# A change to a kernel

A Trainium2 kernel in raw Bass. Each change is traced through the code before it is run; then its result is given, and at the end why.

## The inputs

From the reference program:

~~~python
kernel_name = 'mk_prb_d2_jaxref_r8_5363b2'
~~~

The reference program's inputs, by name, type and shape:

~~~text
L0_attn_x: float32 [4, 512, 256]
L0_attn_Wq: float32 [2048, 256]
L0_attn_Wkv: float32 [256, 256]
L0_attn_Wkvh: float32 [32, 256]
L0_attn_Wg: float32 [32, 256]
L0_attn_Wout: float32 [256, 2048]
L0_ffn_gate: float32 [256, 32]
L0_ffn_gate_up_proj: float32 [32, 256, 192]
L0_ffn_down_proj: float32 [32, 96, 256]
L1_attn_Wq: float32 [256, 256]
L1_attn_bq: float32 [256]
L1_attn_Wk: float32 [256, 64]
L1_attn_bk: float32 [64]
L1_attn_Wv: float32 [256, 64]
L1_attn_bv: float32 [64]
L1_attn_Wo: float32 [64, 256]
L1_attn_bo: float32 [256]
L1_ffn_norm_w: float32 [256]
L1_ffn_gate_w: float32 [32, 256]
L1_ffn_w13: float32 [32, 256, 256]
L1_ffn_w2: float32 [32, 128, 256]
L1_ffn_shared_gate_w: float32 [256, 128]
L1_ffn_shared_up_w: float32 [256, 128]
L1_ffn_shared_down_w: float32 [128, 256]
~~~

## The kernel

This version passes the check below. Parts that the changes do not touch are left out, as marked.

~~~python
from contextlib import ExitStack, contextmanager
import numpy as np
import concourse.bass as bass
import concourse.mybir as mybir
F32 = mybir.dt.float32
F32R = mybir.dt.float32r
BF16 = mybir.dt.bfloat16
I32 = mybir.dt.int32
U32 = mybir.dt.uint32
ALU = mybir.AluOpType
ACT = mybir.ActivationFunctionType
AX = mybir.AxisListType
P = 128
BATCH, SEQ, EMB = 4, 512, 256
TOKENS = BATCH * SEQ
TILES = TOKENS // P
ROWS = SEQ // P
KC = EMB // P
EXPERTS, TOPK = 32, 4
SLOT_TILES = 96
SLOTS = SLOT_TILES * P
USED_TILES = (TOKENS * TOPK + EXPERTS * (P - 1)) // P
UNROLL = 4
STEPS = 8
# ... lines 25 to 30 stand in the diff
GROUPS1 = 4
MASKED = -1e30
PARTS_AT, W_PARTS_AT = 1024, 2 * KC * SEQ
# ... lines 34 to 40 stand in the diff
    for n, w in _CONST.items():
        if n == name:
# ... lines 43 to 48 left out
def make_buffers(nc, ctx):
    s = Buffers()
    def sb(name, shape, dt=F32):
        t = ctx.enter_context(nc.sbuf_tensor(name, shape, dt))
        return t
    s.const = sb("const", [P, CONST_W])
    s.identb = sb("identb", [P, P], BF16)
    s.maskb = sb("maskb", [P, P], BF16)
# ... lines 57 to 63 stand in the diff
    big_a_at = nc.sbuf_base
    s.big_a = sb("big_a", [P, 80 * 256])
    s.parts = nc.alloc_sbuf_tensor_at("parts", [P, PARTS_W], F32R, offset=big_a_at + 4 * PARTS_AT)
    s.parts1 = nc.alloc_sbuf_tensor_at("parts1", [P, 8 * SEQ], F32R, offset=big_a_at + 4 * 2 * SEQ)
    s.big_b = sb("big_b", [P, 32 * 256])
    probs_at = nc.sbuf_base
    s.probs = sb("probs", [P, 2, 1280])
# ... lines 71 to 75 left out
    s.wq = sb("wq", [P, 2, KC, P])
# ... lines 77 to 79 left out
    s.kh = sb("kh", [P, TILES, 2 * H0])
    s.weight = sb("weight", [P, TILES, TOPK])
# ... lines 82 to 87 stand in the diff
    s.rsum = sb("rsum", [P, 2, ROWS])
    s.stats = sb("stats", [P, TILES, 6])
    s.meanvar = sb("meanvar", [P, TILES, 2])
    s.rstd = sb("rstd", [P, TILES])
    s.ps = [ctx.enter_context(nc.psum_tensor(f"bank{i}", [P, 512], F32)) for i in range(8)]
# ... lines 93 to 105 left out
    s.gath = [s.big_a[:, at:at + UNROLL * EMB].rearrange("p (j e) -> p j e", j=UNROLL) for at in (0, 64 * 256)]
    return s
@contextmanager
def signals(nc, tag):
    made = []
    def sem(name):
        made.append(nc.alloc_semaphore(name=f"{name}_{tag}"))
        return made[-1]
# ... lines 114 to 116 left out
class Link:
    def __init__(self, eng, sem):
        self.eng, self.sem, self.n = eng, sem, 0
    def __call__(self, ins):
        self.n += 1
        ins.then_inc(self.sem, 1)
        self.eng.wait_ge(self.sem, self.n)
# ... lines 124 to 133 stand in the diff
        x_ins = [x_in] + [sem(f"x_in0_{i}") for i in range(1, 4)]
        block = ctx.enter_context(nc.Block())
        @block.sync
        def _(sp):
            xv = d["x"].rearrange("(t p) e -> p t e", p=P)
            sp.dma_start(s.x[:, 0:4], xv[:, 0:4]).then_inc(x_ins[0], 16)
            small = const_at("cos0")[0]
            sp.dma_start(s.const[:, 0:small], d["const"][:, 0:small]).then_inc(const_in, 16)
            for c in range(1, 4):
                sp.dma_start(s.x[:, 4 * c:4 * c + 4], xv[:, 4 * c:4 * c + 4]).then_inc(x_ins[c], 16)
            sp.dma_start(wcat, d["wcat0"].rearrange("(k p) n -> p k n", p=P)).then_inc(w_in, 16)
# ... lines 145 to 155 stand in the diff
        @block.vector
        def _(dve):
            def statistics(c):
# ... lines 159 to 161 left out
                for t in range(4 * c, 4 * c + 4):
                    dve.wait_ge(stat, t + 1)
                    nc.vector.bn_aggr(s.meanvar[:, t, :], s.stats[:, t, :]).then_inc(aggr, 1)
                dve.wait_ge(aggr, 4 * c + 4)
                nc.vector.tensor_scalar(s.rstd[:, 4 * c:4 * c + 4], s.meanvar[:, 4 * c:4 * c + 4, 1], 1e-5, None,
                                        ALU.add).then_inc(var_ready, 1)
            def normalise(c):
                dve.wait_ge(std_ready, c + 1)
                rstd = s.rstd[:, 4 * c:4 * c + 4]
# ... lines 171 to 177 stand in the diff
                statistics(c)
                normalise(c - 1)
            dve.wait_ge(const_in, 16)
            nc.vector.tensor_copy(s.identb[:], s.c("ident")).then_inc(cast, 1)
            nc.vector.tensor_copy(s.maskb[:], s.c("mask")).then_inc(cast, 1)
            nc.vector.tensor_copy(s.beforeb[:], s.c("before")).then_inc(cast, 1)
            nc.vector.tensor_copy(s.onesb[:], s.c("ones")).then_inc(cast, 1)
# ... lines 185 to 192 left out
        def _(act):
            for c in range(4):
                act.wait_ge(var_ready, c + 1)
                rstd = s.rstd[:, 4 * c:4 * c + 4]
                nc.scalar.activation(rstd, rstd, ACT.Sqrt).then_inc(std_ready, 1)
            for g in range(TILES // 4 * KC):
                act.wait_ge(turned, g + 1)
                nc.scalar.activation(s.xnT[:, g % KC, g // KC * 512:(g // KC + 1) * 512], s.ps[g % 4][:, :],
                                     ACT.Copy).then_inc(xnT_ready, 1)
            for g in range(TILES // 2):
                act.wait_ge(proj_done, 2 * g + 2)
                src = s.ps[4 + g % 4][:, 0:2 * PROJ0].rearrange("p (t n) -> p t n", t=2)
                nc.scalar.activation(s.vp[:, 2 * g:2 * g + 2, :], src[:, :, PV0:PV0 + D0], ACT.Copy).then_inc(vp_out, 1)
        @block.tensor
        def _(pe):
# ... lines 208 to 235 left out
GAIN_AT, PROJ_AT, ROUTE_AT = 0, 4096, 5120
# ... lines 237 to 240 left out
    at = TAIL1
# ... lines 242 to 248 left out
    at = 0
# ... lines 250 to 253 left out
    nw, gate, sg, su, sd = views
# ... lines 255 to 258 left out
    at = b % 2 * 4 * SEQ
    return [s.parts1[:, at + i * SEQ:at + (i + 1) * SEQ] for i in range(4)]
def route_block(nc, s, d, layer, xs_zeroed=None):
    n = TILES * EXPERTS
    at = ROUTE_AT
# ... lines 264 to 272 left out
    picked = [te(scratch()) for _ in range(TOPK)]
# ... lines 274 to 276 left out
    top, arg, argf = tk(scratch(TILES * 8)), tk(scratch(TILES * 8).bitcast(U32)), tk(scratch(TILES * 8))
    slot_f, shifted_top = scratch(TOPK * TILES), tk(scratch(TOPK * TILES))
# ... lines 279 to 281 left out
    tile_col = scratch(1)
    assert at <= 48 * 256
    def over_experts(a):
        return a.unsqueeze(2).to_broadcast([P, TILES, EXPERTS])
# ... lines 286 to 292 stand in the diff
        proj, gate = kg[:, :, 0:2 * H0], kg[:, :, 2 * H0:4 * H0]
        mag, logf, soft, cum = (te(s.big_a[:, GAIN_AT + i * ng:GAIN_AT + (i + 1) * ng]) for i in range(4))
        khT = s.probs[0:H0, :, :].rearrange("p a n -> p (a n)")[:, 0:TOKENS]
# ... lines 296 to 298 left out
    else:
        _, _, sg, su, sd = shared_weights(s)
# ... lines 301 to 308 left out
    with signals(nc, f"r{layer}") as sem, ExitStack() as ctx:
        row_read = sem("row_read")
        dlink, top_ready, weights_exp, many_ready, counted, ranked = map(
            sem, ("dlink", "top", "weights_exp", "many", "counted", "ranked"))
        ntile_ready, ends_done, col_ready, row_done, slots_done = map(sem, ("ntile", "ends", "col", "row", "slots"))
        logf_ready, soft_ready, summed, exp_ready, gained, kh_ready, kh_turned, khT_ready, kh_out = map(
            sem, ("logf", "soft", "summed", "expcum", "gained", "kh", "kh_turned", "khT", "kh_out"))
        alink, kp_done, kp_out, kp_ready = map(sem, ("alink", "kp_done", "kp_out", "kp_ready"))
        projected, taken, gated, silu_done, hid_ready, down_done, x_added = map(
            sem, ("projected", "taken", "gated", "silu", "hid", "down", "x_added"))
# ... lines 319 to 324 stand in the diff
            def _(sp):
                gu, dn = d["gu1"].rearrange("(k p) n -> p k n", p=P), d["dn1"]
                sp.dma_start(s.dn1[:, EARLY_DN1:], dn[:, EARLY_DN1:]).then_inc(early_in, 16)
                sp.dma_start(s.gu1[:, 1, EARLY_GU1:], gu[:, 1, EARLY_GU1:]).then_inc(early_in, 16)
                for b in range(BATCH):
                    q_hi, q_lo, k_hi, k_lo = (a.bitcast(F32) for a in parts1(s, b))
                    stack = d["stack1"][b]
                    sp.wait_ge(high_ready, 2 * b + 2)
                    sp.dma_start(stack[0, :, 0], q_hi).then_inc(stored[b % 2], 16)
                    sp.dma_start(stack[2, :, 0], q_hi).then_inc(stored[b % 2], 16)
                    sp.dma_start(stack[0, :, 1], k_hi).then_inc(stored[b % 2], 16)
                    sp.dma_start(stack[1, :, 1], k_hi).then_inc(stored[b % 2], 16)
                    sp.wait_ge(low_ready, 2 * b + 2)
                    sp.dma_start(stack[1, :, 0], q_lo).then_inc(stored[b % 2], 16)
                    sp.dma_start(stack[2, :, 1], k_lo).then_inc(stored[b % 2], 16)
                for i in range(2):
                    sp.wait_ge(stored[i], 16 * 6 * BATCH // 2)
                sp.wait_ge(early_in, 32)
        if layer == 0:
            @block.sync
            def _(sp):
# ... lines 346 to 352 stand in the diff
                h = D0 // 2
# ... lines 354 to 362 left out
            else:
                def split_low(b):
# ... lines 365 to 368 left out
                    nc.gpsimd.tensor_tensor(q_lo, q_full, q_hi.bitcast(F32), ALU.subtract).then_inc(low_ready, 1)
# ... lines 370 to 375 stand in the diff
                    split_low(b)
                for k in range(TOPK):
                    pool.wait_ge(moved[k], 16 * EARLY_TILES)
        @block.scalar
        def _(act):
# ... lines 381 to 400 left out
            else:
                def split_high(b):
                    q_hi, _, k_hi, _ = parts1(s, b)
# ... lines 404 to 419 left out
        def _(pe):
# ... lines 421 to 431 left out
            def ends():
                pe.wait_ge(ntile_ready, 1)
                nc.tensor.matmul(ENDS[:, :], ntile, s.c("before")[0:EXPERTS, 0:2 * EXPERTS],
# ... lines 435 to 441 stand in the diff
                    return a.rearrange("p (b i h) -> p b i h", b=BATCH, i=ROWS)
# ... lines 443 to 447 left out
                        mm = nc.tensor.matmul(SUMS[step][:, at + j * w:at + ROWS * w], s.c("ones"),
                                              flat[:, at:at + (ROWS - j) * w], start=False,
                                              stop=b == BATCH - 1 and j == ROWS - 1)
                mm.then_inc(summed, 1)
# ... lines 452 to 468 left out
                        mm = nc.tensor.transpose(s.ps[4 + c][0:H0, i * P:(i + 1) * P], s.kh[:, 4 * c + i, 0:H0], s.c("ident"))
# ... lines 470 to 517 left out
        def _(dve):
# ... lines 519 to 559 left out
            for k in range(TOPK):
                ins = v.tensor_tensor(onehot[k], over_tiles(s.c("iota")), over_experts(argf[:, :, k]), ALU.is_equal)
                if k % 2:
                    link(ins)
                    ins = v.tensor_tensor(pair[k // 2], onehot[k - 1], onehot[k], ALU.add)
# ... lines 565 to 570 stand in the diff
            if layer == 1:
                take(0)
# ... lines 573 to 589 left out
            link(v.tensor_scalar(ended, ENDS[:, 1:EXPERTS + 1], s.c("index"), None, ALU.is_le))
# ... lines 591 to 604 left out
            link(ins)
            slots = slot_f.rearrange("p (k t) -> p k t", k=TOPK)
# ... lines 607 to 616 stand in the diff
                hidden(b - 1)
                take(b)
# ... lines 619 to 624 stand in the diff
        nc.gpsimd.indirect_dma_start(
            out=d["xs"], out_offset=bass.IndirectOffsetOnAxis(ap=slot[:, k, t:t + 1], axis=0),
            in_=s.xn[:, t, :], in_offset=None, bounds_check=SLOTS - 1, oob_is_err=False,
        ).then_inc(scattered[k], 16)
ROW_AT = [0, P, 3 * P, 6 * P]
# ... lines 630 to 642 left out
QUERY_TERMS = [(k, wp, xp) for k in range(KC) for wp, xp in ((0, 0), (0, 1), (1, 0))]
LAST_BANKS = (5, 3, 4, 0)
def attention_block0(nc, s, d, rows, extra):
# ... lines 646 to 664 left out
    with signals(nc, f"a{rows[0]}") as sem, ExitStack() as ctx:
# ... lines 666 to 668 left out
        turned, out_a, weighted, o_ready = map(sem, ("turned", "outa", "weighted", "o_ready"))
        wout_done, x_added = map(sem, ("wout_done", "x_added"))
        w_in = [sem(f"wq_in{i}") for i in range(2)]
        kh_in = [sem(f"kh_in{i}") for i in range(2)]
        gathered = [sem(f"gathered{i}") for i in range(UNROLL)]
        gu_in, stat, aggr = map(sem, ("gu_in", "stat", "aggr"))
        block = ctx.enter_context(nc.Block())
        @block.sync
        def _(sp):
            wq = d["wq0"].rearrange("(h k p) n -> p h k n", k=KC, p=P)
            for u in range(NU):
                bi, h, par = u // H0, u % H0, u % 2
                if u >= 2:
                    sp.wait_ge(wlow, u - 1)
                sp.dma_start(s.wq[:, par], wq[:, h]).then_inc(w_in[par], 16)
                if u >= 2:
                    sp.wait_ge(k_ready, u - 1)
                b = rows[bi]
                sp.dma_start(s.khb[:, par], d["khT"][h:h + 1, b * SEQ:(b + 1) * SEQ].to_broadcast([P, SEQ])
                             ).then_inc(kh_in[par], 16)
            if extra == "scatter":
                sp.wait_ge(q_done, NU)
                sp.wait_ge(wout_done, ROWS * (len(rows) - 1))
                sp.dma_start(s.gu0, d["gu0"].rearrange("(k p) n -> p k n", p=P)).then_inc(gu_in, 16)
                sp.wait_ge(gu_in, 16)
# ... lines 694 to 911 left out
        def _(act):
# ... lines 913 to 932 left out
            def outs(u):
# ... lines 934 to 936 left out
                for j in TURN_ORDER:
# ... lines 938 to 940 left out
                    nc.scalar.activation(s.probsT[:, COL_AT[j]:COL_AT[j] + w], s.ps[bank][:, at:at + w], ACT.Copy,
                                         scale=s.kh[:, rows[bi] * ROWS + j, H0 + h:H0 + h + 1]).then_inc(out_a, 1)
# ... lines 943 to 962 left out
def expert_block(nc, s, d, layer):
# ... lines 964 to 970 stand in the diff
                       for i in range(3))
# ... lines 972 to 1001 stand in the diff
            def read_expert(i):
                pe.reg_load(expert[i % (LAG + 3)], s.tile_expert[0:1, i:i + 1])
            def expert_of(i):
                return pe.snap(expert[i % (LAG + 3)], min_val=0, max_val=EXPERTS - 1)
            def turn_rows(i, k):
                if k == 0:
                    pe.wait_ge(x_in[i % UNROLL], 16 * (i // UNROLL + 1))
# ... lines 1009 to 1027 left out
                nc.tensor.transpose(s.ps[4 + i % 2][0:inter, 0:P], hid[:, i % 2, :], s.c("ident")).then_inc(hid_turned, 1)
# ... lines 1029 to 1055 left out
        def _(act):
            def gate(i):
                act.wait_ge(gu_done, i + 1)
                if i >= 2:
                    act.wait_ge(hid_ready, i - 1)
                nc.scalar.activation(silu[:, i % 2, :], s.ps[2 + i % 2][:, 0:inter], ACT.Silu).then_inc(silu_done, 1)
            def out(i):
                j = i % UNROLL
# ... lines 1064 to 1079 stand in the diff
            def rowsT_out(i):
                dve.wait_ge(turned, i + 1)
                if i >= 2:
                    dve.wait_ge(gu_done, i - 1)
                v.tensor_copy(rowsT[:, i % 2, :], s.ps[i % 2][:, 0:EMB]).then_inc(rowsT_ready, 1)
            def hidden(i):
                dve.wait_ge(silu_done, i + 1)
                if i >= 2:
                    dve.wait_ge(hid_turned, i - 1)
                v.tensor_tensor(hid[:, i % 2, :], silu[:, i % 2, :], s.ps[2 + i % 2][:, inter:W], ALU.mult).then_inc(hid_ready, 1)
            def hidT_out(i):
                dve.wait_ge(hid_turned, i + 1)
# ... lines 1092 to 1104 stand in the diff
    return [a.rearrange("p (i n) -> p i n", i=ROWS) for a in (s.qT[:, 0], s.qT[:, 1], s.kT[:, 0], s.kT[:, 1])]
def norm_block1(nc, s, d):
    xn1 = s.big_a[:, 0:TILES * EMB].rearrange("p (t e) -> p t e", t=TILES)
    xfT = s.big_b[:, 0:KC * TOKENS].rearrange("p (k n) -> p k n", k=KC)
    nw, gate, sg, su, sd = shared_weights(s)
    rms = s.kh[:, 0, 0:TILES]
# ... lines 1111 to 1113 left out
    with signals(nc, "n1") as sem, ExitStack() as ctx:
        w_in, attn_in, var_ready, std_ready, rstd_ready, xn_ready = map(
            sem, ("w_in", "attn_in", "var", "std", "rstd", "xn"))
# ... lines 1117 to 1120 left out
        block = ctx.enter_context(nc.Block())
        @block.sync
        def _(sp):
            def kchunks(a):
                return a.rearrange("(k p) n -> p k n", p=P)
            def load(name, src, k=None):
                dst = attn1_view(s, name)
                sp.dma_start(dst if k is None else dst.rearrange("p (k n) -> p k n", k=k), src).then_inc(attn_in, 16)
# ... lines 1129 to 1145 left out
        def _(pool):
            add = nc.gpsimd.tensor_tensor
            link = Link(pool, plink)
            pool.wait_ge(attn_in, 16 * 10)
            link(add(wqs, raw_q[:, :, 0], raw_q[:, :, 1], ALU.add))
            link(add(wqs, wqs, raw_q[:, :, 2], ALU.add))
            link(add(wqs, wqs, raw_q[:, :, 3], ALU.add))
            link(add(bqs, bq[:, 0:1], bq[:, 1:2], ALU.add))
            link(add(bqs, bqs, bq[:, 2:3], ALU.add))
            link(add(bqs, bqs, bq[:, 3:4], ALU.add))
            for c in range(4):
                pool.wait_ge(xn_ready, 4 * c + 4)
                tiles = slice(4 * c, 4 * c + 4)
                link(add(s.x[:, tiles], s.x[:, tiles], xn1[:, tiles], ALU.add))
        @block.vector
        def _(dve):
# ... lines 1162 to 1165 left out
            v.reciprocal(s.rstd[:], s.rstd[:]).then_inc(rstd_ready, 1)
# ... lines 1167 to 1169 left out
            v.tensor_scalar(rms, rms, 1e-6, None, ALU.add).then_inc(ms_ready, 1)
            for t in range(TILES):
                v.tensor_scalar(xn1[:, t, :], s.x[:, t, :], s.meanvar[:, t, 0:1], s.rstd[:, t:t + 1],
                                ALU.subtract, ALU.mult).then_inc(xn_ready, 1)
            dve.wait_ge(rms_std, 1)
            v.reciprocal(rms, rms).then_inc(rms_ready, 1)
            dve.wait_ge(rms_ready, 1)
# ... lines 1177 to 1183 stand in the diff
        @block.scalar
        def _(act):
            a = nc.scalar.activation
            act.wait_ge(var_ready, 1)
            a(s.rstd[:], s.rstd[:], ACT.Sqrt).then_inc(std_ready, 1)
            act.wait_ge(ms_ready, 1)
            a(rms, rms, ACT.Sqrt).then_inc(rms_std, 1)
            for dst, turned, out in ((s.xnT, turned_n, xnT_ready), (xfT, turned_f, xfT_ready)):
                for g in range(TILES // 4 * KC):
                    act.wait_ge(turned, g + 1)
                    a(dst[:, g % KC, g // KC * 512:(g // KC + 1) * 512], s.ps[g % 4][:, :], ACT.Copy).then_inc(out, 1)
        @block.tensor
        def _(pe):
            def logits(c):
# ... lines 1198 to 1221 left out
def attention_block1(nc, s, d):
# ... lines 1223 to 1232 left out
    with signals(nc, "c") as sem, ExitStack() as ctx:
        scored, maxed, shift_ready, producted, score_ready, exped = map(
            sem, ("scored", "maxed", "shift", "producted", "score", "exped"))
        weighted, head_out, summed, recip_ready, normed, wo_done, x_added = map(
# ... lines 1237 to 1243 stand in the diff
            gu, dn = d["gu1"].rearrange("(k p) n -> p k n", p=P), d["dn1"]
            def load_stack(u):
                b, h = divmod(u, H1)
                for part in range(3):
                    sp.dma_start(s.stacks[part * HP1:(part + 1) * HP1, u % STACKS1].bitcast(F32),
                                 d["stack1"][b, part, h * HP1:(h + 1) * HP1].rearrange("l a n -> l (a n)")
                                 ).then_inc(stack_in[u % STACKS1], 16)
# ... lines 1251 to 1256 stand in the diff
                    z = a + EARLY_GU1 // 8
                    sp.dma_start(s.gu1[:, :, a:z], gu[:, :, a:z]).then_inc(w_in, 16)
                    sp.dma_start(s.gu1[:, 0, EARLY_GU1 + a:EARLY_GU1 + z], gu[:, 0, EARLY_GU1 + a:EARLY_GU1 + z]
                                 ).then_inc(w_in, 16)
                elif u < 12:
                    a = (u - 8) * EARLY_DN1 // 4
                    z = a + EARLY_DN1 // 4
                    sp.dma_start(s.dn1[:, a:z], dn[:, a:z]).then_inc(w_in, 16)
                if u + STACKS1 < NU:
                    sp.wait_ge(producted, u + 1)
                    load_stack(u + STACKS1)
# ... lines 1268 to 1273 stand in the diff
                for t, k in late[len(late) * u // NU:len(late) * (u + 1) // NU]:
                    scatter_tile(nc, s, d, 1, t, moved, (k,))
            for k in range(TOPK):
                pool.wait_ge(moved[k], 16 * (TILES - EARLY_TILES))
        @block.tensor
        def _(pe):
# ... lines 1280 to 1282 left out
            def mask(bank, at, w, stop, transposed):
# ... lines 1284 to 1394 left out
            v.tensor_copy(s.onesr[:], s.c("ones")).then_inc(ones_ready, 1)
# ... lines 1396 to 1403 left out
        def _(act):
            def exps(u):
                for n, (bank, tiles) in enumerate(SCORES1_T):
                    at, w = PROBS1_AT[n], sum(ROWS - j for j, _ in tiles) * P
                    act.wait_ge(score_ready, len(SCORES1_T) * u + n + 1)
                    if n == 0 and u >= 2:
                        act.wait_ge(weighted, u - 1)
                    nc.scalar.activation(probsT[u % 2][:, at:at + w], s.ps[bank][:, 0:w], ACT.Exp).then_inc(exped, 1)
            def head_of(u):
                b, h = divmod(u, H1)
                lanes = slice(h * HP1, (h + 1) * HP1)
                act.wait_ge(weighted, u + 1)
                if b >= 2 and h == 0:
                    act.wait_ge(wo_done, 2 * (b - 1))
                nc.scalar.activation(heads[b % 2][lanes], HEAD_BANK[lanes, :], ACT.Copy).then_inc(head_out, 1)
            for u in range(NU):
                exps(u)
# ... lines 1421 to 1457 stand in the diff
MAXED1 = {0: 1, 1: 3, 2: 4}
# ... lines 1459 to 1462 left out
def constants():
    i = np.arange(P)
    c = np.zeros((P, CONST_W), np.float32)
    def put(name, v):
        a, b = const_at(name)
        c[:, a:b] = v
    put("ident", np.eye(P))
    put("before", i[:, None] < i[None, :])
    put("upto", i[:, None] <= i[None, :])
    put("ones", 1.0)
# ... lines 1473 to 1478 stand in the diff
    put("cos0", np.tile(np.cos(ang), (2, 1)))
    put("sin0", np.concatenate([np.sin(ang), -np.sin(ang)]))
# ... lines 1481 to 1485 left out
    return c, np.concatenate(rotate1, axis=1).astype(np.float32)
def layout(inputs):
    w = {k: np.asarray(v) for k, v in inputs.items()}
# ... lines 1489 to 1494 stand in the diff
    out["wout0"] = w["L0_attn_Wout"].T
    out["gu0"] = w["L0_ffn_gate_up_proj"].transpose(1, 0, 2).reshape(EMB, EXPERTS * 2 * I0)
# ... lines 1497 to 1499 left out
    def spread(a, parts):
        picked = a[..., np.concatenate(parts)]
        return picked.reshape(*picked.shape[:-2], -1)
    wq = w["L1_attn_Wq"].reshape(EMB, H1, GROUPS1, D1).transpose(0, 2, 1, 3)
# ... lines 1504 to 1526 left out
def program(nc, d):
    with ExitStack() as ctx:
        s = make_buffers(nc, ctx)
        with signals(nc, "xs") as sem:
            xs_zeroed = sem("xs_zeroed")
# ... lines 1532 to 1541 left out
def kernel(**inputs):
    import concourse.bacc as bacc
    from concourse.bass_utils import run_bass_kernel_spmd
    arrays = layout(inputs)
# ... lines 1546 to 1552 stand in the diff
    result = run_bass_kernel_spmd(nc, [{f"in_{name}": a for name, a in arrays.items()}], core_ids=[0])
    return result.results[0]["out"].reshape(BATCH, SEQ, EMB)
~~~

## The check

Each version is built for the chip and then run in the instruction-level simulator with its race detector on. The run must end, and the outputs must be finite and agree with the reference within bounds. A version can fail by a data race, a semaphore race, a deadlock, NaN or inf, wrong values, a read of memory that it has not written, or a refusal by the build. The simulator fills memory that was never written with NaN and refuses most reads of bytes that still belong to an earlier tile.

## Change 1, to the kernel above

~~~diff
--- before.py
+++ after.py
@@ -25,6 +25,13 @@
 EARLY_TILES = 6
 CAP1 = 2 * TOKENS * TOPK // EXPERTS
 OUT_OF_RANGE = 1 << 16
+XW = EMB + 2 * TOPK
+EXPERT_AT, DEST_AT = EMB, EMB + TOPK
+TRASH = UNROLL * P
+PLACES = 8
+ZEROS = 16
+ZERO_W = SLOT_TILES * XW // ZEROS
+LAST_ROW_TILE = CAP1 // P - 1
 H0, D0, I0 = 16, 128, 96
 H1, D1, I1 = 4, 16, 128
 HP1 = 32
@@ -34,7 +41,7 @@
 PARTS_W = W_PARTS_AT + 2 * 2 * KC * P
 PV0, PKH0, PG0, PGATE0 = 0, D0, D0 + 2 * H0, D0 + 4 * H0
 PROJ0 = PGATE0 + EXPERTS
-_CONST = dict(ident=P, before=P, upto=P, ones=P, mask=P, iota=EXPERTS, index=1,
+_CONST = dict(ident=P, before=P, upto=P, ones=P, mask=P, iota=EXPERTS, index=1, trash=UNROLL,
               cos0=SEQ, sin0=SEQ)
 def const_at(name):
     at = 0
@@ -57,7 +64,7 @@
     s.beforeb = sb("beforeb", [P, P], BF16)
     s.onesb = sb("onesb", [P, P], BF16)
     s.x = sb("x_res", [P, TILES, EMB])
-    s.xn = sb("xn", [P, TILES, EMB])
+    s.xn = sb("xn", [P, TILES, XW])
     xnT_at = nc.sbuf_base
     s.xnT = sb("xnT", [P, KC, TOKENS])
     s.xlow = nc.alloc_sbuf_tensor_at("xlow", [P, KC, TOKENS], F32R, offset=xnT_at)
@@ -82,6 +89,10 @@
     s.slot_w = sb("slot_w", [P, TOPK, TILES], I32)
     s.slot_r = sb("slot_r", [P, TOPK, TILES], I32)
     s.tile_expert = sb("tile_expert", [1, SLOT_TILES], I32)
+    s.tile_tag = sb("tile_tag", [P, SLOT_TILES])
+    s.place = sb("place", [P, PLACES], I32)
+    s.place_f = sb("place_f", [P, UNROLL])
+    s.last_tile = sb("last_tile", [P, 1], I32)
     s.logits = sb("logits", [P, TILES, EXPERTS])
     s.negmax = sb("negmax", [P, 2, ROWS])
     s.psumrow = sb("sumrow", [P, 2, ROWS])
@@ -124,10 +135,10 @@
 def norm_block0(nc, s, d, xs_zeroed):
     wcat = s.big_a[:, 0:KC * PROJ0].rearrange("p (k n) -> p k n", k=KC)
     wk = key_weights(s)
-    zeros = s.big_a[:, 48 * 256:56 * 256]
+    zeros = s.big_a[:, 48 * 256:48 * 256 + ZERO_W]
     kg = s.big_a[:, 4096:4096 + TILES * 4 * H0].rearrange("p (t n) -> p t n", t=TILES)
     with signals(nc, "n0") as sem, ExitStack() as ctx:
-        const_in, x_in, w_in, zero_made = map(sem, ("const_in", "x_in0", "w_in0", "zero_made"))
+        const_in, x_in, w_in, dest_in, zero_made = map(sem, ("const_in", "x_in0", "w_in0", "dest_in", "zero_made"))
         cast, stat, aggr, var_ready, std_ready, rstd_ready, xn_ready = map(
             sem, ("cast", "stat0", "aggr0", "var0", "std0", "rstd0", "xn0"))
         turned, xnT_ready, proj_done, vp_out, kg_out = map(sem, ("turned0", "xnT0", "proj0", "vp_out", "kg_out"))
@@ -145,11 +156,13 @@
             sp.dma_start(s.const[:, small:], d["const"][:, small:]).then_inc(w_in, 16)
             sp.dma_start(wk, d["wk0"].rearrange("(k p) n -> p k n", p=P)).then_inc(w_in, 16)
             sp.dma_start(s.wout, d["wout0"].rearrange("(h p) n -> p h n", p=P)).then_inc(w_in, 16)
+            sp.dma_start(s.xn[:, :, DEST_AT:XW], d["dest"].rearrange("p (t k) -> p t k", t=TILES)).then_inc(dest_in, 16)
             sp.wait_ge(zero_made, 1)
             xs = d["xs"].rearrange("(p r) e -> p (r e)", p=P)
-            for c in range(12):
-                sp.dma_start(xs[:, 2048 * c:2048 * (c + 1)], zeros).then_inc(xs_zeroed, 16)
+            for c in range(ZEROS):
+                sp.dma_start(xs[:, ZERO_W * c:ZERO_W * (c + 1)], zeros).then_inc(xs_zeroed, 16)
             sp.wait_ge(w_in, 16 * 4)
+            sp.wait_ge(dest_in, 16)
         @block.gpsimd
         def _(pool):
             nc.gpsimd.memset(zeros, 0.0).then_inc(zero_made, 1)
@@ -171,7 +184,7 @@
                 nc.vector.reciprocal(rstd, rstd).then_inc(rstd_ready, 1)
                 dve.wait_ge(rstd_ready, c + 1)
                 for t in range(4 * c, 4 * c + 4):
-                    nc.vector.tensor_scalar(s.xn[:, t, :], s.x[:, t, :], s.meanvar[:, t, 0:1], s.rstd[:, t:t + 1],
+                    nc.vector.tensor_scalar(s.xn[:, t, 0:EMB], s.x[:, t, :], s.meanvar[:, t, 0:1], s.rstd[:, t:t + 1],
                                             ALU.subtract, ALU.mult).then_inc(xn_ready, 1)
             statistics(0)
             for c in range(1, 4):
@@ -286,7 +299,7 @@
     def over_tiles(a):
         return a.unsqueeze(1).to_broadcast([P, TILES, EXPERTS])
     RANK, small = s.ps[0], s.ps[1]
-    COUNT, ENDS, TILE_ROW = small[0:EXPERTS, 0:P], small[:, P:P + 2 * EXPERTS], small[0:1, 2 * P:2 * P + SLOT_TILES]
+    COUNT, ENDS, TILE_ROW = small[0:EXPERTS, 0:P], small[:, P:P + 2 * EXPERTS], small[:, 2 * P:2 * P + SLOT_TILES]
     if layer == 0:
         ng = TILES * 2 * H0
         kg = s.big_a[:, PROJ_AT:PROJ_AT + TILES * 4 * H0].rearrange("p (t n) -> p t n", t=TILES)
@@ -319,6 +332,7 @@
         moved = [sem(f"moved{k}") for k in range(TOPK)]
         rotated, high_ready, low_ready, early_in = map(sem, ("rotated", "high", "low", "early_in"))
         stored = [sem(f"stored{i}") for i in range(2)]
+        tagged, place_found = sem("tagged"), sem("place_found")
         block = ctx.enter_context(nc.Block())
         if layer == 1:
             @block.sync
@@ -346,7 +360,7 @@
                 sp.wait_ge(khT_ready, 4)
                 sp.dma_start(d["khT"], khT).then_inc(kh_out, 16)
                 sp.wait_ge(kh_out, 16)
-                sp.wait_ge(xs_zeroed, 16 * 12)
+                sp.wait_ge(xs_zeroed, 16 * ZEROS)
         @block.gpsimd
         def _(pool):
             if layer == 0:
@@ -370,6 +384,7 @@
                     nc.gpsimd.tensor_tensor(k_lo, k_full, k_hi.bitcast(F32), ALU.subtract).then_inc(low_ready, 1)
                 split_low(0)
                 pool.wait_ge(slots_done, 1)
+                pool.wait_ge(tagged, 1)
                 for b in range(1, BATCH):
                     for t in (2 * b - 2, 2 * b - 1):
                         scatter_tile(nc, s, d, 1, t, moved)
@@ -435,7 +450,8 @@
                                  start=True, stop=True).then_inc(ends_done, 1)
             def tile_row():
                 pe.wait_ge(col_ready, 1)
-                nc.tensor.matmul(TILE_ROW[:, :], tile_col[0:SLOT_TILES, :], s.c("ident")[0:SLOT_TILES, 0:SLOT_TILES],
+                nc.tensor.matmul(TILE_ROW[:, :], tile_col[0:SLOT_TILES, :].to_broadcast([SLOT_TILES, P]),
+                                 s.c("ident")[0:SLOT_TILES, 0:SLOT_TILES],
                                  start=True, stop=True).then_inc(row_done, 1)
             def running_sum(step, tri):
                 def by_row(a):
@@ -565,6 +581,8 @@
                     if k == TOPK - 1:
                         link(ins)
             v.tensor_tensor(many, pair[0], pair[1], ALU.add).then_inc(many_ready, 1)
+            v.tensor_scalar(s.xn[:, :, EXPERT_AT:DEST_AT], argf[:, :, 0:TOPK], float(1 + EXPERTS * layer), None,
+                            ALU.add).then_inc(tagged, 1)
             if layer == 0:
                 dve.wait_ge(exp_ready, 1)
                 v.tensor_tensor(logf, proj, cum, ALU.mult).then_inc(gained, 1)
@@ -607,10 +625,21 @@
             if layer == 0:
                 link(v.tensor_copy(s.slot_r[:], slots))
             else:
-                link(v.tensor_copy(s.slot_w[:], slots))
-                v.tensor_scalar(s.slot_r[:], s.slot_w[:], OUT_OF_RANGE - 1, None, ALU.bitwise_and).then_inc(slots_done, 1)
+                v.tensor_copy(s.slot_w[:], slots).then_inc(slots_done, 1)
+                kept = kept_weight(s)
+                v.scalar_tensor_tensor(out=kept[:], in0=slot_f.rearrange("p (k t) -> p t k", k=TOPK),
+                                       scalar=float(OUT_OF_RANGE), in1=s.weight[:], op0=ALU.is_lt, op1=ALU.mult)
             dve.wait_ge(row_done, 1)
-            v.tensor_copy(s.tile_expert[:], TILE_ROW[:, :]).then_inc(row_read, 1)
+            if layer == 1:
+                offset_of = picked[0].rearrange("p t e -> p (t e)")[0:EXPERTS, 0:EXPERTS]
+                v.scalar_tensor_tensor(out=offset_of, in0=ENDS[0:EXPERTS, 0:EXPERTS], scalar=0.0,
+                                       in1=s.c("ident")[0:EXPERTS, 0:EXPERTS], op0=ALU.add, op1=ALU.mult,
+                                       accum_out=s.place_f[0:EXPERTS, 0:1]).then_inc(place_found, 1)
+                dve.wait_ge(place_found, 1)
+                v.tensor_scalar(s.last_tile[0:EXPERTS, :], s.place_f[0:EXPERTS, 0:1], float(LAST_ROW_TILE),
+                                float(USED_TILES - 1), ALU.add, ALU.min)
+                link(v.tensor_scalar(s.tile_tag[:], TILE_ROW[:, :], float(1 + EXPERTS), None, ALU.add))
+            v.tensor_copy(s.tile_expert[:], TILE_ROW[0:1, :]).then_inc(row_read, 1)
             if layer == 0:
                 return
             for b in range(1, BATCH):
@@ -619,6 +648,11 @@
                 add_down(b - 1)
             hidden(BATCH - 1)
             add_down(BATCH - 1)
+def kept_weight(s):
+    return s.slot_r.bitcast(F32).rearrange("p k t -> p (k t)").rearrange("p (t k) -> p t k", k=TOPK)
+def route_scratch(s, i):
+    at = ROUTE_AT + i * TILES * EXPERTS
+    return s.big_a[:, at:at + TILES * EXPERTS].rearrange("p (t e) -> p t e", t=TILES)
 def scatter_tile(nc, s, d, layer, t, scattered, choices=range(TOPK)):
     slot = s.slot_r if layer == 0 else s.slot_w
     for k in choices:
@@ -964,7 +998,7 @@
     inter = I0 if layer == 0 else I1
     gu, dn = (s.gu0, s.dn0) if layer == 0 else (s.gu1, s.dn1)
     W = 2 * inter
-    rows_in = s.probs[:].rearrange("p a n -> p (a n)")[:, 0:UNROLL * EMB].rearrange("p (j e) -> p j e", j=UNROLL)
+    rows_in = s.probs[:].rearrange("p a n -> p (a n)")[:, 0:UNROLL * XW].rearrange("p (j e) -> p j e", j=UNROLL)
     rowsT = s.probsT[:, 0:2 * EMB].rearrange("p (j n) -> p j n", j=2)
     outs = s.rope.rearrange("p a (b e) -> p (a b) e", e=EMB)
     silu, hid, hidT = (s.khb.rearrange("p a n -> p (a n)")[:, 2 * P * i:2 * P * (i + 1)].rearrange("p (j n) -> p j n", j=2)
@@ -972,30 +1006,62 @@
     silu, hid = silu[:, :, 0:inter], hid[:, :, 0:inter]
     LAG, DOWN_CHUNKS = (8, 8) if layer == 0 else (2, 0)
     if layer == 0:
-        at = UNROLL * EMB
+        at = UNROLL * XW
         hidT = s.probs[:].rearrange("p a n -> p (a n)")[:, at:at + (LAG + 2) * P].rearrange("p (j n) -> p j n", j=LAG + 2)
     HELD = LAG + 2 if layer == 0 else 2
+    LAST_LAG, IN_FLIGHT = 7, 3
+    matched = s.wq[:].rearrange("p a k n -> p (a k n)")[:, 0:2 * TOPK].rearrange("p (j k) -> p j k", j=2)
     with signals(nc, f"e{layer}") as sem, ExitStack() as ctx:
         turned, rowsT_ready, gu_done, silu_done, hid_ready, hid_turned, hidT_ready, down_done, out_ready = map(
             sem, ("turned", "rowsT", "gu_done", "silu", "hid", "hid_turned", "hidT", "down", "out"))
         w_in = sem("w_in")
         x_in = [sem(f"x_in{j}") for j in range(UNROLL)]
         y_out = [sem(f"y_out{j}") for j in range(UNROLL)]
+        last_out = [sem(f"last_out{j}") for j in range(UNROLL)]
+        met, placed = sem("met"), sem("placed")
         block = ctx.enter_context(nc.Block())
         N = USED_TILES
         @block.sync
         def _(sp):
+            def last_row(i):
+                sp.wait_ge(out_ready, i + 1)
+                sp.dma_start(d["last"][i:i + 1, :], outs[P - 1:P, i % UNROLL]).then_inc(last_out[i % UNROLL], 16)
             for i in range(N):
                 if i >= UNROLL:
                     sp.wait_ge(turned, i - UNROLL + 1)
+                    if layer == 1:
+                        sp.wait_ge(met, i - UNROLL + 1)
                 sp.dma_start(rows_in[:, i % UNROLL], d["xs"][i * P:(i + 1) * P, :]).then_inc(x_in[i % UNROLL], 16)
                 if UNROLL - 1 <= i < UNROLL - 1 + DOWN_CHUNKS // 2:
                     for c in range(2):
                         w = EXPERTS * EMB // DOWN_CHUNKS
                         at = (2 * (i - UNROLL + 1) + c) * w
                         sp.dma_start(dn[:, at:at + w], d["dn0"][:, at:at + w]).then_inc(w_in, 16)
+                if layer == 1 and i >= LAST_LAG:
+                    last_row(i - LAST_LAG)
+            if layer == 1:
+                for i in range(N - LAST_LAG, N):
+                    last_row(i)
+                for j in range(UNROLL):
+                    sp.wait_ge(last_out[j], 16 * len(range(j, N, UNROLL)))
             if DOWN_CHUNKS:
                 sp.wait_ge(w_in, 16 * DOWN_CHUNKS)
+        if layer == 1:
+            @block.gpsimd
+            def _(pool):
+                for i in range(N):
+                    j = i % UNROLL
+                    pool.wait_ge(placed, i + 1)
+                    pool.wait_ge(out_ready, i + 1)
+                    if i >= IN_FLIGHT:
+                        ago = i - IN_FLIGHT
+                        pool.wait_ge(y_out[ago % UNROLL], 16 * (ago // UNROLL + 1))
+                    nc.gpsimd.indirect_dma_start(
+                        out=d["yk"], out_offset=bass.IndirectOffsetOnAxis(ap=s.place[:, i % PLACES:i % PLACES + 1], axis=0),
+                        in_=outs[:, j], in_offset=None,
+                    ).then_inc(y_out[j], 16)
+                for j in range(UNROLL):
+                    pool.wait_ge(y_out[j], 16 * len(range(j, N, UNROLL)))
         @block.tensor
         def _(pe):
             expert = [pe.alloc_register(f"expert{j}_e{layer}") for j in range(LAG + 3)]
@@ -1064,16 +1130,20 @@
                 act.wait_ge(down_done, i + 1)
                 if i >= UNROLL:
                     act.wait_ge(y_out[j], 16 * (i // UNROLL))
+                    if layer == 1:
+                        act.wait_ge(last_out[j], 16 * (i // UNROLL))
                 nc.scalar.activation(outs[:, j], s.ps[6 + i % 2][:, 0:EMB], ACT.Copy).then_inc(out_ready, 1)
-                act.wait_ge(out_ready, i + 1)
-                act.dma_start(d["ys"][i * P:(i + 1) * P, :], outs[:, j]).then_inc(y_out[j], 16)
+                if layer == 0:
+                    act.wait_ge(out_ready, i + 1)
+                    act.dma_start(d["ys"][i * P:(i + 1) * P, :], outs[:, j]).then_inc(y_out[j], 16)
             for i in range(N + LAG):
                 if i < N:
                     gate(i)
                 if i >= LAG:
                     out(i - LAG)
-            for j in range(UNROLL):
-                act.wait_ge(y_out[j], 16 * len(range(j, N, UNROLL)))
+            if layer == 0:
+                for j in range(UNROLL):
+                    act.wait_ge(y_out[j], 16 * len(range(j, N, UNROLL)))
         @block.vector
         def _(dve):
             v = nc.vector
@@ -1092,13 +1162,37 @@
                 if i >= HELD:
                     dve.wait_ge(down_done, i - HELD + 1)
                 v.tensor_copy(hidT[0:inter, i % HELD, :], s.ps[4 + i % 2][0:inter, 0:P]).then_inc(hidT_ready, 1)
+            def meet(i):
+                row = rows_in[:, i % UNROLL]
+                dve.wait_ge(x_in[i % UNROLL], 16 * (i // UNROLL + 1))
+                if i >= UNROLL:
+                    dve.wait_ge(placed, i - UNROLL + 1)
+                v.scalar_tensor_tensor(out=matched[:, i % 2], in0=row[:, EXPERT_AT:DEST_AT], scalar=s.tile_tag[:, i:i + 1],
+                                       in1=row[:, DEST_AT:XW], op0=ALU.is_equal, op1=ALU.mult,
+                                       accum_out=s.place_f[:, i % UNROLL:i % UNROLL + 1]).then_inc(met, 1)
+            def place(i):
+                if i >= PLACES:
+                    ago = i - PLACES
+                    dve.wait_ge(y_out[ago % UNROLL], 16 * (ago // UNROLL + 1))
+                dve.wait_ge(met, i + 1)
+                v.tensor_tensor(s.place[:, i % PLACES:i % PLACES + 1], s.place_f[:, i % UNROLL:i % UNROLL + 1],
+                                s.c("trash")[:, i % UNROLL:i % UNROLL + 1], ALU.max).then_inc(placed, 1)
+            if layer == 1:
+                for i in range(2):
+                    meet(i)
             for i in range(2):
                 rowsT_out(i)
+                if layer == 1:
+                    place(i)
             for i in range(N + 2):
                 if i < N:
                     hidden(i)
+                if layer == 1 and i + 2 < N:
+                    meet(i + 2)
                 if i + 2 < N:
                     rowsT_out(i + 2)
+                    if layer == 1:
+                        place(i + 2)
                 if 1 <= i < N + 1:
                     hidT_out(i - 1)
 def values1(s):
@@ -1177,7 +1271,7 @@
             dve.wait_ge(w_in, 16 * 5)
             for t in range(TILES):
                 dve.wait_ge(xn_ready, t + 1)
-                v.scalar_tensor_tensor(out=s.xn[:, t, :], in0=xn1[:, t, :], scalar=rms[:, t:t + 1], in1=nw,
+                v.scalar_tensor_tensor(out=s.xn[:, t, 0:EMB], in0=xn1[:, t, :], scalar=rms[:, t:t + 1], in1=nw,
                                        op0=ALU.mult, op1=ALU.mult).then_inc(xf_ready, 1)
             dve.wait_ge(logits_done, 1)
             v.tensor_copy(s.logits[:], s.ps[7][:, :].rearrange("p (t e) -> p t e", t=TILES)).then_inc(logits_out, 1)
@@ -1237,7 +1331,7 @@
             sem, ("weighted", "head_out", "summed", "recip", "normed", "wo_done", "x_added"))
         stack_in = [sem(f"stack_in{i}") for i in range(STACKS1)]
         moved = [sem(f"moved{i}") for i in range(TOPK)]
-        w_in, sums_in, ones_ready = sem("w_in"), sem("sums_in"), sem("ones_ready")
+        w_in, sums_in, ones_ready, dropped = sem("w_in"), sem("sums_in"), sem("ones_ready"), sem("dropped")
         block = ctx.enter_context(nc.Block())
         @block.sync
         def _(sp):
@@ -1251,6 +1345,7 @@
             for u in range(STACKS1):
                 load_stack(u)
             sp.dma_start(sums, d["sums1"]).then_inc(sums_in, 16)
+            sp.wait_ge(dropped, 2 * TOPK)
             for u in range(NU):
                 if u < 8:
                     a = u * EARLY_GU1 // 8
@@ -1268,6 +1363,14 @@
             sp.wait_ge(w_in, 16 * 20)
         @block.gpsimd
         def _(pool):
+            link = Link(pool, dropped)
+            full, part = route_scratch(s, 9), route_scratch(s, TOPK)
+            for k in range(TOPK):
+                w = s.weight[:, :, k].unsqueeze(2).to_broadcast([P, TILES, EXPERTS])
+                link(nc.gpsimd.tensor_tensor(part if k else s.logits[:], route_scratch(s, k), w, ALU.mult))
+                if k:
+                    link(nc.gpsimd.tensor_tensor(s.logits[:], s.logits[:], part, ALU.add))
+            link(nc.gpsimd.tensor_tensor(s.logits[:], s.logits[:], full, ALU.mult))
             late = [(t, k) for t in range(EARLY_TILES, TILES) for k in range(TOPK)]
             for u in range(NU):
                 pool.wait_ge(shift_ready, u + 1)
@@ -1421,37 +1524,95 @@
                 if u:
                     head_of(u - 1)
             head_of(NU - 1)
+DIAGONAL = (2, 3)
+LAST_SUM_BANKS = (4, 5, 6, 7, 0, 1, 2, 3)
 def combine_block1(nc, s, d):
-    gath = s.big_a[:, 0:TILES * TOPK * EMB].rearrange("p (j e) -> p j e", j=TILES * TOPK)
+    planes = s.big_a[:, 0:TILES * TOPK * EMB].rearrange("p (k t e) -> p k t e", k=TOPK, t=TILES)
+    last = s.big_b[0:EXPERTS, 0:EMB]
+    droppedT = s.big_b[0:EXPERTS, EMB:EMB + TOKENS]
+    at = EMB + TOKENS
+    diag = s.big_b[:, at:at + len(DIAGONAL) * TOKENS].rearrange("p (k t n) -> p k t n", k=len(DIAGONAL), t=TILES)
+    weight = kept_weight(s)
+    direct = [k for k in range(TOPK) if k not in DIAGONAL]
+    PAIRS = TILES // 2
     with signals(nc, "m") as sem, ExitStack() as ctx:
-        x_added, y_stored = sem("x_added"), sem("y_stored")
-        gathered = [sem(f"gathered{t}") for t in range(TILES)]
+        x_added, y_stored, last_in, diag_ready, turned, droppedT_ready, summed = map(
+            sem, ("x_added", "y_stored", "last_in", "diag", "turned", "droppedT", "summed"))
+        plane_in = [sem(f"plane_in{g}") for g in range(PAIRS)]
         block = ctx.enter_context(nc.Block())
+        yk = d["yk"][TRASH:, :].rearrange("(k t p) e -> p k t e", k=TOPK, t=TILES)
+        ADDS = 2 * len(direct) + 1
+        def load(eng, g, k):
+            eng.dma_start(planes[:, k, 2 * g:2 * g + 2], yk[:, k, 2 * g:2 * g + 2]).then_inc(plane_in[g], 16)
         @block.sync
         def _(sp):
             out = d["out"].rearrange("(t p) e -> p t e", p=P)
-            for g in range(TILES // 2):
-                sp.wait_ge(x_added, 2 * TOPK * (g + 1))
+            for g in range(PAIRS):
+                for k in direct:
+                    load(sp, g, k)
+            for g in range(PAIRS):
+                sp.wait_ge(x_added, ADDS * (g + 1))
                 sp.dma_start(out[:, 2 * g:2 * g + 2], s.x[:, 2 * g:2 * g + 2]).then_inc(y_stored, 16)
-            sp.wait_ge(y_stored, 16 * TILES // 2)
+            sp.wait_ge(y_stored, 16 * PAIRS)
         @block.gpsimd
         def _(pool):
-            for t in range(TILES):
-                for k in range(TOPK):
-                    nc.gpsimd.indirect_dma_start(
-                        out=gath[:, t * TOPK + k], out_offset=None, in_=d["ys"],
-                        in_offset=bass.IndirectOffsetOnAxis(ap=s.slot_r[:, k, t:t + 1], axis=0),
-                    ).then_inc(gathered[t], 16)
+            nc.gpsimd.indirect_dma_start(
+                out=last, out_offset=None, in_=d["last"],
+                in_offset=bass.IndirectOffsetOnAxis(ap=s.last_tile[0:EXPERTS, :], axis=0)).then_inc(last_in, 16)
+        @block.scalar
+        def _(act):
+            a = nc.scalar.activation
+            def diagonals(g):
+                for t in (2 * g, 2 * g + 1):
+                    for n, k in enumerate(DIAGONAL):
+                        a(diag[:, n, t], s.c("ident"), ACT.Copy, scale=weight[:, t, k:k + 1]).then_inc(diag_ready, 1)
+            for g in range(PAIRS):
+                for k in DIAGONAL:
+                    load(act, g, k)
+            diagonals(0)
+            for c in range(4):
+                act.wait_ge(turned, c + 1)
+                a(droppedT[:, c * 4 * P:(c + 1) * 4 * P], s.ps[c][0:EXPERTS, :], ACT.Copy,
+                  scale=1.0 / OUT_OF_RANGE).then_inc(droppedT_ready, 1)
+            for g in range(1, PAIRS):
+                diagonals(g)
+        @block.tensor
+        def _(pe):
+            for c in range(4):
+                for i in range(4):
+                    mm = nc.tensor.transpose(s.ps[c][0:EXPERTS, i * P:(i + 1) * P], s.logits[:, 4 * c + i, :], s.c("ident"))
+                mm.then_inc(turned, 1)
+            for g in range(PAIRS):
+                bank = LAST_SUM_BANKS[g]
+                if bank < 4:
+                    pe.wait_ge(droppedT_ready, bank + 1)
+                pe.wait_ge(plane_in[g], 16 * TOPK)
+                pe.wait_ge(diag_ready, 2 * len(DIAGONAL) * (g + 1))
+                for i in range(2):
+                    t, at = 2 * g + i, i * EMB
+                    for n, k in enumerate(DIAGONAL):
+                        nc.tensor.matmul(s.ps[bank][:, at:at + EMB], diag[:, n, t], planes[:, k, t], start=n == 0, stop=False)
+                    if i == 0:
+                        pe.wait_ge(last_in, 16)
+                        pe.wait_ge(droppedT_ready, g // 2 + 1)
+                    mm = nc.tensor.matmul(s.ps[bank][:, at:at + EMB], droppedT[:, t * P:(t + 1) * P], last, start=False, stop=True)
+                mm.then_inc(summed, 1)
         @block.vector
         def _(dve):
-            for t in range(TILES):
-                dve.wait_ge(gathered[t], 16 * TOPK)
-                for k in range(TOPK):
-                    if k:
-                        dve.wait_ge(x_added, TOPK * t + k)
-                    nc.vector.scalar_tensor_tensor(out=s.x[:, t, :], in0=gath[:, t * TOPK + k],
-                                                   scalar=s.weight[:, t, k:k + 1], in1=s.x[:, t, :],
-                                                   op0=ALU.mult, op1=ALU.add).then_inc(x_added, 1)
+            v = nc.vector
+            for g in range(PAIRS):
+                dve.wait_ge(plane_in[g], 16 * TOPK)
+                for n, k in enumerate(direct):
+                    for i in range(2):
+                        t = 2 * g + i
+                        if n:
+                            dve.wait_ge(x_added, ADDS * g + 2 * (n - 1) + i + 1)
+                        v.scalar_tensor_tensor(out=s.x[:, t, :], in0=planes[:, k, t], scalar=weight[:, t, k:k + 1],
+                                               in1=s.x[:, t, :], op0=ALU.mult, op1=ALU.add).then_inc(x_added, 1)
+                dve.wait_ge(summed, g + 1)
+                dve.wait_ge(x_added, ADDS * g + 2 * len(direct))
+                v.tensor_tensor(s.x[:, 2 * g:2 * g + 2, :], s.x[:, 2 * g:2 * g + 2, :],
+                                s.ps[LAST_SUM_BANKS[g]][:, :].rearrange("p (t e) -> p t e", t=2), ALU.add).then_inc(x_added, 1)
 STACKS1 = 4
 SCORES1 = ((0, ((3, 0),)), (1, ((2, 0), (0, 384))), (2, ((1, 0),)))
 MAXIMA1 = ((3, 0, 0), (2, 1, 0), (0, 1, 384), (1, 2, 0))
@@ -1473,6 +1634,7 @@
     put("mask", np.where(i[None, :] > i[:, None], MASKED, 0.0))
     put("iota", np.arange(EXPERTS)[None, :])
     put("index", i[:, None])
+    put("trash", i[:, None] + P * np.arange(UNROLL)[None, :])
     pos = np.arange(SEQ, dtype=np.float32)
     inv = (np.float32(10000.0) ** (-np.arange(0, D0, 2, dtype=np.float32) / D0)).astype(np.float32)
     ang = inv[:, None] * pos[None, :]
@@ -1489,6 +1651,9 @@
     const, rotate1 = constants()
     out = {"const": const, "rotate1": rotate1, "x": w["L0_attn_x"].reshape(TOKENS, EMB)}
     kvT = w["L0_attn_Wkv"].T
+    token = np.arange(TOKENS).reshape(TILES, P)
+    dest = TRASH + token.T[:, :, None] + TOKENS * np.arange(TOPK)[None, None, :]
+    out["dest"] = dest.reshape(P, TILES * TOPK).astype(np.float32)
     out["wcat0"] = np.concatenate([kvT[:, D0:], w["L0_attn_Wkvh"].T, w["L0_attn_Wg"].T, w["L0_ffn_gate"]], axis=1)
     out["wk0"] = kvT[:, 0:D0]
     out["wq0"] = w["L0_attn_Wq"].T.reshape(KC, P, H0, D0).transpose(2, 0, 1, 3).reshape(H0 * KC * P, D0)
@@ -1546,7 +1711,8 @@
     nc = bacc.Bacc("TRN2", target_bir_lowering=False, num_devices=1)
     d = {name: nc.dram_tensor(f"in_{name}", a.shape, mybir.dt.float32, kind="ExternalInput").ap()
          for name, a in arrays.items()}
-    for name, shape in dict(khT=(H0, TOKENS), stack1=(BATCH, 3, P, 2, SEQ), xs=(SLOTS, EMB), ys=(USED_TILES * P, EMB)).items():
+    for name, shape in dict(khT=(H0, TOKENS), stack1=(BATCH, 3, P, 2, SEQ), xs=(SLOTS, XW), ys=(USED_TILES * P, EMB),
+                             yk=(TRASH + TOPK * TOKENS, EMB), last=(USED_TILES, EMB)).items():
         d[name] = nc.dram_tensor(f"{name}_dram", shape, mybir.dt.float32).ap()
     d["out"] = nc.dram_tensor("out", (TOKENS, EMB), mybir.dt.float32, kind="ExternalOutput").ap()
     program(nc, d)
~~~

### Trace

1. The hunks in order.
- Constants: `XW` = 264, `EXPERT_AT` 256, `DEST_AT` 260, `TRASH` 512, `ZERO_W` = 96·264/16 = 1584, `CAP1` 512, `LAST_ROW_TILE` 3; `trash` joins `const`.
- Buffers: `xn` widens; `tile_tag`, `place`, `place_f`, `last_tile` are new.
- `norm_block0`: `dest` load on `dest_in`; 16 zeroing DMAs; `xn[..., 0:EMB]`.
- `route_block`: `TILE_ROW` on 128 partitions; `tagged`, `place_found`; `kept_weight` in `slot_r`; `last_tile`, `tile_tag`.
- `expert_block`: rows of 264; `meet`, `place`, a GpSimd scatter to `yk`, `last_row` stores.
- `norm_block1`: `xn[..., 0:EMB]`.
- `attention_block1`: GpSimd builds dropped weights in `logits`, semaphore `dropped`.
- `combine_block1`: plain loads of `yk`, diagonal matmuls, banks `LAST_SUM_BANKS`.
- Host: `trash`, `dest`, tensors `yk`, `last`.

2. Zeroing. 16 × 1584 = 25344 = 96 × 264, all of `xs`, and the wait is `16 * ZEROS`. `zeros` spans 12288..13872, inside the old range. `sp.wait_ge(dest_in, 16)` closes the `dest` load. Growth is about 1 KiB per partition; the total cannot be formed.

3. Tags. The write `s.xn[:, :, EXPERT_AT:DEST_AT]` reads `argf`, already read by the linked `onehot` instructions. In layer 1 `pool.wait_ge(tagged, 1)` precedes the early scatter. In layer 0 the scatter stands in `attention_block0`, a later block. Tags are 1..32 in layer 0 and 33..64 in layer 1, and `tile_tag` is expert + 33, so stale and zero rows cannot match.

4. End of the DVE stream in `route_block`, layer 1. `kept` reads `slot_f`, linked by `link(ins)` just before, and writes `slot_r`, which layer 1's scatter does not read (`slot = ... s.slot_w`). `offset_of` overwrites the first 32 columns of `picked[0]` on 32 partitions with no wait of its own. Its last use is in lines left out. `dve.wait_ge(place_found, 1)` guards `last_tile`. `kept` and `last_tile` carry no increment but are read only in a later block. `route_scratch(s, 0)` is not `picked[0]` if `onehot` is allocated first; lines 264 to 272 are left out, so indices 0..4 and 9 cannot be confirmed.

5. `expert_block` layout. `USED_TILES` = (8192 + 32·127)//128 = 95. `rows_in` takes 1056 columns; layer 0's `hidT` runs to 1056 + 1280 = 2336 ≤ 2560. Reuse of `rows_in[i % 4]` now also waits `met ≥ i − 3`, so `meet(i − 4)` has read it.

6. `place_f` and `place`. `meet(i)` writes slot i % 4 after `placed ≥ i − 3`; `place(i)` reads after `met ≥ i + 1`. `place` slot i % 8 is rewritten after scatter i − 8 has its 16 on `y_out`. The scatter waits `placed` and `out_ready`. All four edges have a line.

7. `matched[:, i % 2]`: is the write of `meet(i)` ordered after that of `meet(i − 2)`? The explicit wait covers `place(i − 4)` only. The DVE order is meet0, meet1, rowsT0, place0, rowsT1, place1, hidden0, meet2, rowsT2, place2, hidden1, meet3. `place(0)` waits `met ≥ 1` before meet2; `place(1)` waits `met ≥ 2` before meet3; in general `place(i − 2)` precedes `meet(i)`. That wait orders the two writes.

8. Counts on `y_out[j]`. Scatter i + 4 needs `out_ready ≥ i + 5`, and `out(i + 4)` waited `y_out[j] ≥ 16·(i//4 + 1)`, so one DMA per slot is in flight. For i = 8, `place` waits `y_out[0] ≥ 16`; scatter 4 may be running, but it was issued after the value reached 16. `last_out[j]` has the same chain. Trash rows p + 128·(i % 4) are unique within one DMA, and the same rows recur four tiles later, behind the `IN_FLIGHT` wait on tile i − 3 and the `y_out` wait in `out`.

9. Is there a cycle? ACT's `out(i)` stands after `gate(i + 2)` and needs `last_row(i − 4)`, issued on SP after load i + 3. Load i + 3 needs `turned` and `met` of tile i − 1. `last_row(i − 4)` needs `out(i − 4)`. DVE issues `meet(k + 2)` in trip k, needing load k + 2, which stands behind `last_row(k − 6)`, hence `out(k − 6)`. That needs `hidT_out(k − 6)`, done in trip k − 5. `place(k + 2)` needs scatter k − 6, the same depth. How far PE's `turn_rows` runs ahead is left out. Final waits: 24, 24, 24, 23 DMAs per slot, as `len(range(j, N, UNROLL))` gives. The printed lines hold no cycle.

10. `attention_block1`. Links: k = 0 one, k = 1..3 two each, one last: 8 = `2 * TOPK`. SP holds the `gu1` loads until then. The first `STACKS1` calls of `load_stack` and the `sums` load go earlier; where `stacks` and `sums` lie is left out.

11. `combine_block1`, PSUM. Trip g uses banks 4, 5, 6, 7, 0, 1, 2, 3, once each. Banks 0..3 are rewritten after `droppedT_ready ≥ bank + 1`. `diag_ready ≥ 4(g + 1)` matches four increments per pair. For i = 1, `start=True` clears the bank's written bits after group i = 0 has ended; the Trainium skill's page "PSUM — Partial Sum Buffer" states that bits are cleared and data kept, so columns 0..255 survive. DVE reads after `summed ≥ g + 1`. `ADDS` = 5; the waits are 5g + 1, 5g + 2, then 5g + 4. `plane_in[g] ≥ 64` is the full count of four loads. `big_b` use is 256 + 2048 + 4096 = 6400 ≤ 8192; `planes` 16384 ≤ 20480.

12. Who writes every row of `yk`? It is a new DRAM tensor and no printed line zeroes it. Row 512 + token + 2048k is written only if choice k of the token reached `xs`. A choice over capacity has a slot of at least `OUT_OF_RANGE` = 65536, beyond `bounds_check=SLOTS - 1`, so it is skipped and its `yk` row stays NaN. The old code masked the slot with `bitwise_and` and gathered a written `ys` row. The new code loads all 8192 rows and multiplies by `kept` = 0. NaN · 0 is NaN, so a `kept` of 0 does not make such a row harmless.

13. Does a drop occur? Capacity is 512 against a mean load of 8192/32 = 256. The inputs and the gate weights are not printed. With balanced routing the spread is about 16 and nothing drops; then all rows are written, `logits` × `full` is zero, and the `last` rows gathered (index ≤ 94, all 95 written) add nothing. With skewed layer 1 routing some expert exceeds 512 and step 12 follows for certain.

14. Legality. GpSimd operands are SBUF only. The new DVE instructions take one PSUM input each. The transposes are fp32 into 32 partitions. The broadcast stationary operand of `tile_row` has a step of 0 along the free dimension; the Trainium skill does not say whether that is refused. The `dest` load moves 16-byte runs, 128 per DMA engine, far below the descriptor limit.

15. Weighing. Every printed semaphore edge closes, and no fault is certain on all inputs. The open fault is the unwritten `yk` row of a dropped choice, which depends on data alone. Second come the unseen scratch indices and the overwrite of `picked[0]`. At twice the mean load an overflow is the less likely case. The riskiest new access is the full load of `yk`, closed by the final `pool.wait_ge(y_out[j], ...)` only if no choice drops. The forecast is a pass by a narrow margin, with NaN as the next most likely result.

Verdict before the run: it passes the check (chance of passing: 52 in 100).

### Result

The version passed the check.

## Why change 1 passed

A near version failed with a data race:

~~~text
PsumBankConflict: PSUM bank conflict (core 0): DVE READ(bank1) and the earlier PE WRITE(bank1) both use PSUM bank 1, partitions 0-31, and nothing orders them: the earlier instruction is PE instruction #2914 and engine DVE is only synchronized with PE instructions through #2909.
Prior Instruction I-14473 :  PE Matmult wait:S[col_r1]>=1 out=[dt.float32@bank1_set+256:[[512, 128], [1, 96]]] in=[dt.float32@const_set:[[1701, 96], [1, 96]], dt.float32@big_a_set+11344:[[20480, 96], [0, 128]]] start_tensor_calc=True stop_tensor_calc=True tile_size=(128, 128) tile_position=(0, 0)  update:S[row_r1]++1
[cut]
~~~

From that version to this one:

~~~diff
--- before.py
+++ after.py
@@ -630,4 +630,6 @@
                 v.scalar_tensor_tensor(out=kept[:], in0=slot_f.rearrange("p (k t) -> p t k", k=TOPK),
                                        scalar=float(OUT_OF_RANGE), in1=s.weight[:], op0=ALU.is_lt, op1=ALU.mult)
+            dve.wait_ge(row_done, 1)
+            if layer == 1:
                 offset_of = picked[0].rearrange("p t e -> p (t e)")[0:EXPERTS, 0:EXPERTS]
                 v.scalar_tensor_tensor(out=offset_of, in0=ENDS[0:EXPERTS, 0:EXPERTS], scalar=0.0,
@@ -637,6 +639,4 @@
                 v.tensor_scalar(s.last_tile[0:EXPERTS, :], s.place_f[0:EXPERTS, 0:1], float(LAST_ROW_TILE),
                                 float(USED_TILES - 1), ALU.add, ALU.min)
-            dve.wait_ge(row_done, 1)
-            if layer == 1:
                 link(v.tensor_scalar(s.tile_tag[:], TILE_ROW[:, :], float(1 + EXPERTS), None, ALU.add))
             v.tensor_copy(s.tile_expert[:], TILE_ROW[0:1, :]).then_inc(row_read, 1)
~~~

The tight place is PSUM bank 1. `small` is `s.ps[1]`. `ENDS` holds columns 128..191 and `TILE_ROW` columns 256..351. The change adds a DVE read of `ENDS[0:EXPERTS, 0:EXPERTS]`, which is columns 128..159 on partitions 0..31. `tile_row` writes the same bank on all 128 partitions once `col_ready` is 1.

The rule comes from the Trainium skill's page "PSUM — Partial Sum Buffer": two engines on one bank and 32-partition quadrant collide even at disjoint columns, with an error and mostly wrong reads. The message agrees.

`dve.wait_ge(row_done, 1)` keeps it right. The matmul itself increments `row_done`, and the wait now stands before the `ENDS` read. In the near version the wait came after that read and guarded only the `TILE_ROW` reads. The message names I-14473, with `out` at `bank1_set+256`, waiting on `col_r1` and updating `row_r1`, which is `tile_row` of layer 1. DVE was synchronized only through #2909, short of #2914. The reading instruction is cut off. Partitions 0-31 match the `offset_of` instruction, the only read of bank 1 among the lines that the diff moves behind the wait.

The older read `ENDS[:, 1:EXPERTS + 1]` is linked and likely precedes the `col_ready` increment, which is left out. An input that overflows `CAP1` and leaves `yk` rows unwritten is not run, and that exposure stands in the passing version.

On a chip. No chip run of this version is shown, and a pass in the simulator leaves that open.

The trace in hindsight. Steps 5 to 11 closed the semaphore edges, and step 13's guess of no overflow carried the forecast. The bank 1 risk was missed.

Step 4, "with no wait of its own": `dve.wait_ge(row_done, 1)` stands directly before that instruction and orders its `ENDS` read after `tile_row`. Step 14, "one PSUM input each": `meet`, `place`, `kept` and the tag write take none.

Steps 4, 9 and 10 rested on left-out lines. The pass settles the cycle and the step-0 operand for build and simulator. It settles the scratch indices only in part: where nothing drops, the sum built from indices 0..4 is multiplied by a zero `full`, so its values are not tested. It shows no NaN from `yk`, likely because nothing dropped. Step 12's fault remains for overflowing inputs, not run.

To carry over. When a change adds a VectorE or ScalarE read of a PSUM view, list every matmul that writes the same bank and quadrant, at any columns. Check that a wait that covers that matmul, for example on its own semaphore or on a later matmul's, stands before the new read, or that the matmul itself waits for the read.
